# A change to a kernel

A Trainium2 kernel in raw Bass for eight cores. Each change is traced through the code before it is run; then its result is given, and at the end why.

## The inputs

From the reference program:

~~~python
kernel_name = 'mk_sandwich_d1_jaxref_1024_06d1b7'
~~~

The reference program's inputs, by name, type and shape, before any split over the cores:

~~~text
L0_attn_x: float32 [8, 2048, 1024]
L0_attn_in_proj_w: float32 [4096, 1024]
L0_attn_conv_w: float32 [2048, 1, 4]
L0_attn_conv_b: float32 [2048]
L0_attn_x_proj_w: float32 [33, 2048]
L0_attn_dt_proj_w: float32 [2048, 1]
L0_attn_dt_proj_b: float32 [2048]
L0_attn_A_log: float32 [2048, 16]
L0_attn_D: float32 [2048]
L0_attn_out_proj_w: float32 [1024, 2048]
L0_ffn_Wq: float32 [16, 1024, 64]
L0_ffn_Wk: float32 [16, 1024, 64]
L0_ffn_Wv: float32 [16, 8, 1024, 64]
L0_ffn_Wo: float32 [16, 8, 64, 1024]
L0_ffn_Wsel_v: float32 [16, 8, 1024]
L0_ffn_Wsel_o: float32 [16, 8, 1024]
L0_ffn_ln1_g: float32 [1024]
L0_ffn_ln1_b: float32 [1024]
L0_ffn_ln2_g: float32 [1024]
L0_ffn_ln2_b: float32 [1024]
L0_ffn_W1: float32 [1024, 4096]
L0_ffn_b1: float32 [4096]
L0_ffn_W2: float32 [4096, 1024]
L0_ffn_b2: float32 [1024]
~~~

## The kernel

This version passes the check below. Parts that the changes do not touch are left out, as marked.

~~~python
import numpy as np
import ml_dtypes
from contextlib import ExitStack
import concourse.bass as bass
import concourse.mybir as mybir
from concourse.bass_utils import run_bass_kernel_spmd
F32 = mybir.dt.float32
BF16 = mybir.dt.bfloat16
FP16 = mybir.dt.float16
AF = mybir.ActivationFunctionType
OP = mybir.AluOpType
AX = mybir.AxisListType
bf16 = ml_dtypes.bfloat16
S, D, DIN, NN = 2048, 1024, 2048, 16
ST, DC, KD = 16, 16, 8
TC, TW = 4, 512
HH, PP, EE, FF = 16, 64, 8, 4096
EPS = 1e-5
def _host_prep(inp):
# ... lines 20 to 29 left out
    for nm, key in [("convb", "L0_attn_conv_b"), ("dskip", "L0_attn_D"),
                    ("dtw", "L0_attn_dt_proj_w"), ("dtb", "L0_attn_dt_proj_b")]:
# ... lines 32 to 36 left out
    xp = np.asarray(inp["L0_attn_x_proj_w"], f)
# ... lines 38 to 75 left out
    for nm, key in [("lng1", "L0_ffn_ln1_g"), ("lnb1", "L0_ffn_ln1_b"),
                    ("lng2", "L0_ffn_ln2_g"), ("lnb2", "L0_ffn_ln2_b")]:
# ... lines 78 to 87 left out
def _build():
# ... lines 89 to 108 left out
    d_cosr = din("cosr", [128, S])
    d_sinr = din("sinr", [128, S])
# ... lines 111 to 116 left out
    d_w1b = nc.dram_tensor("w1b", [32, 128, 1024], BF16, kind="Internal").ap()
    d_w2b = nc.dram_tensor("w2b", [32, 128, 1024], BF16, kind="Internal").ap()
# ... lines 119 to 127 left out
    sbt = lambda name, shape, dt: es.enter_context(nc.sbuf_tensor(name, list(shape), dt))
# ... lines 129 to 132 left out
    c_id = sbt("c_id", [128, 128], BF16)
    c_id16 = sbt("c_id16", [128, 128], FP16)
    c_bT = sbt("c_bT", [128, 256], BF16)
    c_eps = sbt("c_eps", [128, 1], F32)
    xc_a = sbt("xc_a", [128, DC * S], BF16)
# ... lines 138 to 146 left out
    def mksem_after(new, old):
        semn[new], cnt[new] = semn[old], 0
        semb[new] = semb.get(old, 0) + cnt[old]
    mksem("qc", "ca", "qcx", *[f"ax{i}" for i in range(8)], *[f"bw{i}" for i in range(6)],
# ... lines 151 to 153 left out
    def inc(inst, name, k=1):
        inst.then_inc(semn[name], k)
        cnt[name] += k
        return cnt[name]
    def wge(eng, name, val):
        if val > 0:
            eng.wait_ge(semn[name], val + semb.get(name, 0))
    DMA_SEMS = set()
    def dma(eng, qname, out, in_):
        DMA_SEMS.add(qname)
        eng.dma_start(out=out, in_=in_).then_inc(semn[qname], 16)
        cnt[qname] += 16
        return cnt[qname]
# ... lines 167 to 172 left out
    sbd = lambda name, shape, dt: esSD.enter_context(nc.sbuf_tensor(name, list(shape), dt))
# ... lines 174 to 180 left out
    mid = sbd("mid", [128, 28 * TW], BF16)
# ... lines 182 to 187 left out
    diagB = [dgall[:, i * NN * 128:(i + 1) * NN * 128] for i in range(8)]
# ... lines 189 to 205 left out
    mksem("dtr0", "dtr1", "dd0", "dd1", "bx", "hp", "ysp", "uu", "ut", "ute", "sk", "dg", "hz",
          "ssr0", "ssr1", "xr0", "xr1", "ln", "lns", *CBS, "wo3",
          "wu", "tt", "te", "qe", "wr0", "wr1")
    NDI = TC * DC
    NG = NDI * NN
    NTOK = TC * 4
    chunk = lambda di: slice((di // DC) * TW, (di // DC + 1) * TW)
    xch = lambda di: xc_tile(di % DC)[:, chunk(di)]
    HT = S // 2
    wxt = ([dgall[:, (8 + j) * 1024:(9 + j) * 1024] for j in range(8)]
           + [w[:] for w in woD] + [srcbD[:]]
           + [xrD[:, 512 * j:512 * j + 512].bitcast(BF16) for j in range(2)] + [mid[:, 12320:13344]])
    WXS = [0, 1, 2, 2, 3, 3, 3, 3, 4, 4, 4, 4, 5, 5, 5, 5]
    xg = lambda i: (cb_sb if (i // 4) % 2 == 0 else dgall)[
        :, (i % 4) * 2048:(i % 4 + 1) * 2048].bitcast(F32)
    xng = [mid[:, 2 * TW * i:2 * TW * (i + 1)] for i in range(2)]
# ... lines 222 to 228 stand in the diff
    dpf = [sbd(f"dpf{j}", [128, DC], F32) for j in range(3)]
    dres = [sbd(f"dres{j}", [128, DC], F32) for j in range(2)]
    bnF = [sbd(f"bnF{i}", [128, 12], F32) for i in range(2)]
# ... lines 232 to 238 stand in the diff
    def bt_pe(t, h):
        wge(t, "xc", h + 1)
        wge(t, "ev", 16)
        for st in range(8):
            last = t.transpose(psTF[h][:, st * 16:(st + 1) * 16],
                               xp_sb[h][0:16, st * 128:(st + 1) * 128],
                               c_id[0:16, 0:16])
        inc(last, "bt")
    def xc_act(s, h):
        wge(s, "xp", h + 1)
        wge(s, "xc", inc(s.copy(xp_sb[h][0:65, :], psO[0:65, :]), "xc"))
# ... lines 250 to 257 stand in the diff
    for i in range(NTD):
        base = (i // 4 + 1) * DC * NN + 40 * (i % 4) + 16
        for k in range(16):
            ops.setdefault(base + 2 * k, []).append(("op", i, k))
        for nm, at in [("lnA", 33), ("xrm", 34), ("lnC", 36), ("lnD", 37), ("src", 39)]:
            ops.setdefault(base + at, []).append((nm, i, 0))
        gt = base + 43 + (7 - (base + 43)) % NN
        ops.setdefault(gt, []).append(("T", i, gt // NN))
        ops.setdefault(gt + 2, []).append(("Te", i, 0))
    for c in range(TC - 1):
        for m in range(16):
            g = (c + 1) * DC * NN + 188 + 4 * m
            ops.setdefault(g, []).append(("qk", c * 16 + m, 0))
            ops.setdefault(g + 1, []).append(("qk", c * 16 + m, 1))
            ops.setdefault(g + 3, []).append(("qke", c * 16 + m, 0))
    for g, nm in [(2, "xc"), (5, "bt"), (6, "be")]:
# ... lines 274 to 325 left out
    def rstd_act(s, b):
# ... lines 327 to 329 left out
        wge(s, "sf", inc(s.activation(nmD[b][:], nmD[b][:], AF.Identity,
                                      scale=rD[b][:, 0:1]), "sf"))
# ... lines 332 to 344 left out
    def op_act(s, nm, i):
# ... lines 346 to 354 left out
        elif nm == "src":
# ... lines 356 to 360 left out
            inc(s.activation(srcbD[:], xrD[:], AF.Identity, scale=rD[1][:, 0:1],
                             bias=nmD[1][:, 0:1]), "lns")
# ... lines 363 to 373 left out
    def dt_act(s, di):
# ... lines 375 to 378 left out
        wge(s, "sf", inc(s.activation(dt[:], dtr_b[(di // DC) % 2][:], AF.Exp,
                                      scale=c_dtw[:, di % DC:di % DC + 1],
                                      bias=c_dtb[:, di % DC:di % DC + 1]), "sf"))
# ... lines 382 to 404 left out
        for sb in range(4):
# ... lines 406 to 439 left out
    def diag_gp(gp, tc, sb, n2):
# ... lines 441 to 443 left out
        idb = bass.AP(c_id[:].tensor, c_id[:].offset, [c_id[:].ap[0], [0, 2], [1, 128]])
        bcol = bass.AP(c_bT[:].tensor, c_bT[:].offset + blk * 16 + n2 * 2,
                       [c_bT[:].ap[0], [1, 2], [0, 128]])
        inc(gp.tensor_tensor(o, idb, bcol, op=OP.mult), "dg")
    QS_CONST = 48
    HAL = []
    order = ([("bn", i) for i in range(6)] + [("rs", 0)] + [("xn", i) for i in range(4)]
             + [x for i in range(4) for x in (("T", i), ("Ev", i))]
             + [("bn", i) for i in range(6, 8)] + [("rs", 1)] + [("xn", i) for i in range(4, 8)]
             + [("bm", 0, 0)] + [x for i in range(4, 8) for x in (("T", i), ("Ev", i))]
             + [("bm", 0, 1)])
    extra = {3: [("bn", 8)], 4: [("bn", 9)], 5: [("bn", 10)], 6: [("bn", 11)],
             7: [("rs", 2)] + [("xn", i) for i in range(8, 12)] + [("bn", 12)],
             8: [("bn", 13)], 9: [("bn", 14), ("T", 8), ("T", 9), ("Ev", 8), ("Ev", 9)],
             10: [("bn", 15), ("T", 10), ("T", 11), ("Ev", 10), ("Ev", 11)],
# ... lines 459 to 465 stand in the diff
            order += [("bm", u, 0), ("bm", u, 1)]
# ... lines 467 to 475 stand in the diff
        for nm, *a in order:
            if nm == "T":
                i = a[0]
# ... lines 479 to 481 left out
                for k in range(8):
                    last = t.transpose(psTF[i % 2][:, k * 128:(k + 1) * 128],
                                       xng[i % 2][:, k * 128:(k + 1) * 128], c_id[:])
# ... lines 485 to 522 left out
    def _(s):
        wge(s, "qc", QS_CONST)
        wge(s, "sf", inc(s.activation(c_A, c_A, AF.Exp), "sf"))
        inc(s.activation(c_A, c_A, AF.Copy, scale=-1.0), "ca")
        for nm, *a in order:
            if nm == "rs":
# ... lines 529 to 532 left out
                wge(s, "sf", inc(s.activation(lvF[:, gs], var, AF.Ln, bias=c_eps[:]), "sf"))
                inc(s.activation(rF[:, gs], lvF[:, gs], AF.Exp, scale=-0.5), "rs")
            elif nm == "Ev":
                i = a[0]
                wge(s, "tn", i + 1)
                dst = bass.AP(act_a[:].tensor, act_a[:].offset + i * 128,
                              [act_a[:].ap[0], [S, 8], [1, 128]])
                inc(s.copy(dst, psTF[i % 2].rearrange("p (j c) -> p j c", j=8)), "ev")
            elif nm == "xs":
                u = a[0]
# ... lines 543 to 550 stand in the diff
                s.copy(x[:, 3:3 + HT], ps)
                if h == 0:
                    inc(s.copy(halF[:, 3 * m:3 * m + 3], ps[:, HT - 3:HT]), "sf")
                else:
                    wge(s, "sf", HAL[m])
                    s.copy(x[:, 0:3], halF[:, 3 * m:3 * m + 3])
                if h == 0:
                    HAL.append(cnt["sf"])
                inc(s.activation(caF[u % 2], ps, AF.Identity, scale=c_convw[:, 4 * m + 3:4 * m + 4],
                                 bias=c_convb[:, m:m + 1]), "t0")
            elif nm == "si":
# ... lines 562 to 567 stand in the diff
            elif nm == "be":
                be_act(s, 0)
            elif nm == "dt0":
# ... lines 571 to 573 left out
            elif nm == "ute0":
                ut_act(s, 0)
    @block.vector
    def _(v):
        wge(v, "qc", QS_CONST)
        v.memset(c_eps[:], EPS)
        src = c_dskip
        for j in range(3):
            wge(v, "vf", inc(v.tensor_copy(dpart[:], src), "vf"))
            wge(v, "vf", inc(v.tensor_copy(dpf[j][:], dpart[:]), "vf"))
            if j < 2:
                wge(v, "vf", inc(v.tensor_tensor(dres[j][:], src, dpf[j][:], op=OP.subtract),
                                 "vf"))
                src = dres[j][:]
        for dc in range(DC):
            for j in range(3):
                o = dc * 384 + j * 128
                last = v.tensor_scalar(ddA[:, o:o + 128], c_id[:], dpf[j][:, dc:dc + 1], None,
                                       op0=OP.mult)
        inc(last, "ddv")
        for nm, *a in order:
            if nm == "xn" and a[0] < 8:
# ... lines 596 to 598 left out
                    wge(v, "tn", i - 1)
                inc(v.tensor_scalar(xng[i % 2], xg(i), mvF[:, 2 * i:2 * i + 1], rF[:, i:i + 1],
                                    op0=OP.subtract, op1=OP.mult), "xn")
# ... lines 602 to 612 stand in the diff
                wge(v, f"ax{i % 8}", 16 * (i // 8 + 1))
                if i >= 2:
                    wge(v, "bn", i - 1)
                bn = bnF[i % 2]
                v.bn_stats(bn[:, 0:6], xg(i)[:, 0:512])
                wge(v, "vf", inc(v.bn_stats(bn[:, 6:12], xg(i)[:, 512:1024]), "vf"))
                inc(v.bn_aggr(mvF[:, 2 * i:2 * i + 2], bn[:]), "bn")
            elif nm == "cv":
# ... lines 621 to 627 stand in the diff
                for kk in range(3):
                    last = v.scalar_tensor_tensor(caF[u % 2], xsF[u % 2][:, kk:kk + HT],
                                                  c_convw[:, 4 * m + kk:4 * m + kk + 1],
                                                  caF[u % 2], op0=OP.mult, op1=OP.add)
                    if kk < 2:
                        wge(v, "vf", inc(last, "vf"))
                inc(last, "cv")
    @block.gpsimd
    def _(gp):
        for m in range(16):
            if m in (0, 2, 4):
                wge(gp, f"ax{(2, 5, 7)[m // 2]}", 16)
            dma(gp, f"bw{WXS[m]}", wxt[m], d_winpx[m])
            if m == 1:
                dma(gp, "qcx", xprojT_sb, d_xprojT)
        for nm, *a in order:
# ... lines 644 to 659 left out
        for dst, src in [(c_pk, d_cpk), (c_id, ident_bf), (c_id16, ident_16)]:
# ... lines 661 to 693 left out
    def _(s):
        for g in range(NG):
# ... lines 696 to 715 left out
            inc(s.activation(daD[g % NDA][:], dtD[di % 2][:], AF.Exp,
                             scale=c_A[:, dc * NN + n: dc * NN + n + 1]), "da")
# ... lines 718 to 785 left out
    def _(sync):
# ... lines 787 to 854 left out
        for tc in range(TC):
# ... lines 856 to 862 left out
        for _, _, fn, args in sorted(ev, key=lambda e: (e[0], e[1])):
            fn(*args)
    esSD.close()
# ... lines 866 to 873 stand in the diff
    big_a = sbt("big_a", [128, 16 * 1024], BF16)
    esGV = ExitStack()
    sbgv = lambda name, shape: esGV.enter_context(nc.sbuf_tensor(name, list(shape), BF16))
    gv_tm = sbgv("gv_tm", [128, S])
    gvo_f = sbgv("gvo_f", [128, S])
    c_sel = sbgv("c_sel", [128, 16 * 128])
    def wslots(u0, u1):
        if u0 < 16:
            ap = big_a[:, u0 * 1024:u1 * 1024]
        elif u0 < 32:
            ap = act_a[:, (u0 - 16) * 1024:(u1 - 16) * 1024]
        else:
            ap = xc_a[:, (u0 - 32) * 1024:(u1 - 32) * 1024]
        return ap.rearrange("p (u c) -> p u c", u=u1 - u0)
    wslot = lambda u: wslots(u, u + 1).squeeze(1)
    cosR = big_a[:, 0:4096].bitcast(F32)
    sinR = big_a[:, 4096:8192].bitcast(F32)
    rsc = [big_a[:, 8192 + j * 1024:9216 + j * 1024].bitcast(F32) for j in range(3)]
    nrm = big_a[0:16, 11264:15360].bitcast(F32)
# ... lines 893 to 904 left out
    patd = nc.inline_tensor(patnp, name="patN").ap()
    NSQ = 4
    esQ = ExitStack()
    sbq = lambda name, shape, dt: esQ.enter_context(nc.sbuf_tensor(name, list(shape), dt))
    psq = lambda name, shape, dt: esQ.enter_context(nc.psum_tensor(name, list(shape), dt))
# ... lines 910 to 920 left out
    c_pat = sbq("c_pat", [128, 6 * 16], BF16)
# ... lines 922 to 929 left out
    mhQ = wr[0:16, 12 * 1024:14 * 1024]
    psO2 = [psq(f"psO2_{i}", [128, 1024], F32) for i in range(2)]
    psSl = [psq(f"psSl{i}", [128, 512], F32) for i in range(2)]
# ... lines 933 to 949 stand in the diff
        wge(eng, "scv", NG)
        wge(eng, "hp", NG // 2)
        wge(eng, "ysp", NG // 2)
        wge(eng, "gy", NDI)
        wge(eng, "qe", QKE3)
        wge(eng, "te", 12)
        wge(eng, "ln", 36)
# ... lines 957 to 1004 stand in the diff
                    last = t.matmul(psSl[b % 2][:, j * 256:(j + 1) * 256],
                                    srcT(k)[:, st * 128:(st + 1) * 128],
# ... lines 1007 to 1009 left out
        elif nm == "op":
            i = a[0]
            if i >= 14:
                wge(t, "ln", 3 * (i - 2) + 2)
            for k in range(16):
                if i == 12 and k % 4 == 0:
                    wge(t, f"wr{k // 4}", 16)
                for hf in range(2):
                    last = t.matmul(psO2[i % 2][:, hf * 512:(hf + 1) * 512],
                                    xc_tile(k)[:, i * 128:(i + 1) * 128],
                                    wr[:, k * 1024 + hf * 512:k * 1024 + (hf + 1) * 512],
                                    start=(k == 0), stop=(k == 15))
# ... lines 1022 to 1029 stand in the diff
                if j == 0 and c >= 1:
                    wge(t, "ne" if part == 0 else "km", c)
                inc(t.matmul(psN[part][0:16, :], c_pat[:, PATOF[m] * 16:(PATOF[m] + 1) * 16],
                             sqQ[x % NSQ][:], start=(j == 0), stop=(j == 7)), "pt")
# ... lines 1034 to 1040 stand in the diff
                                   srQ[i % 2][:, k * 128:(k + 1) * 128], c_id[:])
            inc(last, "tt")
        elif nm == "qk":
            j = a[0]
            m = QKO[j]
            if j == 0:
                wge(t, "te", 16)
            wge(t, f"wq{m // 4}", 16)
            if j >= 4:
                wge(t, "qe", QKE3 + j - 3)
            for k in range(8):
                last = t.matmul(qkbank(j), wr[:, m * 1024 + k * 128:m * 1024 + (k + 1) * 128],
                                srcT(k)[:, cch(3)], start=(k == 0), stop=(k == 7))
            inc(last, "qk3")
    @block.tensor
    def _(t):
        d_done(t)
        for tok in order:
            q_pe(t, *tok)
    def rstdQ(s, b):
        wge(s, "sf", inc(s.activation(lvQ[b][:], mvQ[b][:, 1:2], AF.Ln, bias=c_eps[:]), "sf"))
        s.activation(rQ[b][:], lvQ[b][:], AF.Exp, scale=-0.5)
        wge(s, "sf", inc(s.activation(nmQ[b][:], mvQ[b][:, 0:1], AF.Copy, scale=-1.0), "sf"))
        wge(s, "sf", inc(s.activation(nmQ[b][:], nmQ[b][:], AF.Identity,
                                      scale=rQ[b][:, 0:1]), "sf"))
# ... lines 1066 to 1083 stand in the diff
            if b >= 2:
                wge(s, "tk", b - 1)
            s.copy(lgQ[b % 2][:], psSl[b % 2][:])
            inc(s.activation(sgQ[b % 2][:], psSl[b % 2][:], AF.Sigmoid), "sle")
        elif nm == "xrm":
            i = a[0]
            wge(s, "ln", 3 * i + 1)
            rstdQ(s, 0)
            wge(s, f"xr{i % 2}", 16 * (i // 2 + 1))
            inc(s.activation(xrQ[i % 2][:], xrQ[i % 2][:], AF.Identity,
                             bias=nmQ[0][:, 0:1]), "lns")
        elif nm == "src":
            i = a[0]
            wge(s, "ln", 3 * i + 3)
# ... lines 1098 to 1101 left out
            inc(s.activation(srQ[i % 2][:], xrQ[i % 2][:], AF.Identity, scale=rQ[1][:, 0:1],
                             bias=nmQ[1][:, 0:1]), "lns")
        elif nm == "Te":
            i = a[0]
            wge(s, "tt", i + 1)
            dst = bass.AP(act_a[:].tensor, act_a[:].offset + i * 128,
                          [act_a[:].ap[0], [S, 8], [1, 128]])
            inc(s.copy(dst, psT(i).bitcast(BF16).rearrange(
                "p (j c) -> p j c", j=8)), "te")
        elif nm == "qe":
            j = a[0]
            wge(s, "qk3", j + 1)
            inc(s.copy(role(QKO[j])[:, cch(3)], qkbank(j)), "qe")
# ... lines 1115 to 1120 stand in the diff
            inc(s.activation(mhQ, nrm, AF.Exp, scale=0.5, bias=nmk[0:16, :]), "mhr")
    @block.scalar
    def _(s):
# ... lines 1124 to 1144 stand in the diff
        inc(v.bn_aggr(mvQ[b][:], bnQ[:]), "ln")
    def q_dve(v, nm, *a):
        if nm == "rope":
            rope(v, *a)
        elif nm == "lnA":
            i = a[0]
            wge(v, "qo", i - 11)
            if i >= 13:
                wge(v, "ln", 3 * i)
            statsQ(v, psO2[i % 2], 0)
        elif nm == "lnC":
            i = a[0]
            wge(v, "lns", 2 * i + 1)
            inc(v.scalar_tensor_tensor(xrQ[i % 2][:], psO2[i % 2][:], rQ[0][:, 0:1],
                                       xrQ[i % 2][:], op0=OP.mult, op1=OP.add), "ln")
        elif nm == "lnD":
# ... lines 1161 to 1174 left out
            wge(v, "vf", inc(v.tensor_reduce(gm1[:], g8(lg[:]), axis=AX.X, op=OP.max), "vf"))
            wge(v, "vf", inc(v.tensor_tensor(g8(gsc[:]), g8(lg[:]), mb(gm1), op=OP.is_ge), "vf"))
            wge(v, "vf", inc(v.scalar_tensor_tensor(gsc[:], gsc[:], -1e30, lg[:],
                                                    op0=OP.mult, op1=OP.add), "vf"))
            wge(v, "vf", inc(v.tensor_reduce(gm2[:], g8(gsc[:]), axis=AX.X, op=OP.max), "vf"))
            wge(v, "vf", inc(v.tensor_tensor(g8(gsc[:]), g8(lg[:]), mb(gm2), op=OP.is_ge), "vf"))
# ... lines 1181 to 1191 left out
        elif nm == "km":
            c = a[0]
            wge(v, "pt", 16 * (c + 1))
            inc(v.tensor_reduce(kmx[0:16, c:c + 1], psN[1][0:16, :], axis=AX.X, op=OP.max), "km")
            if c == 3:
                wge(v, "km", 4)
                inc(v.tensor_reduce(nmk[0:16, :], kmx[0:16, :], axis=AX.X, op=OP.max), "km")
    @block.vector
    def _(v):
        d_done(v)
        for tok in order:
            q_dve(v, *tok)
    @block.gpsimd
    def _(gp):
        d_done(gp)
# ... lines 1207 to 1221 stand in the diff
                wge(sync, "lns", 2 * i - 2)
            dma(sync, f"xr{i % 2}", xrQ[i % 2][:], d_x[i * 128:(i + 1) * 128, :])
        def stores(i):
            wge(sync, "ln", 3 * i + 2)
            dma(sync, f"sx{i % 2}", d_x1sp[i * 128:(i + 1) * 128, :], xrQ[i % 2][:])
            wge(sync, "lns", 2 * i + 2)
# ... lines 1228 to 1233 stand in the diff
        xrq_ld(15)
        wge(sync, "qo", 4)
        for g in range(4):
# ... lines 1237 to 1241 left out
        dma(sync, "mh", d_mhat, mhQ)
    esQ.close()
    for new, old in zip([f"wl{j}" for j in range(16)],
                        [*CBS, *WOS, "dd0", "dd1", "dtr0", "dtr1"]):
        mksem_after(new, old)
# ... lines 1247 to 1265 left out
    mksem("vm", "sc", "ex", "av", "vp", "vv", "rl", "on", "one", "hq0", "hq1")
    NP, TP = 8, 256
    WLS = [f"wl{j}" for j in range(16)]
    mksem("gg", "om", "oa", "e1", "e2", "e3", "e5", "okp0", "okp1", "okp2", "okp3",
          "ok0", "ok1", "sr0", "sr1", "as0", "as1", "lnc")
    gix = lambda P, h, j: (P * HH + h) * 2 + j + 1
# ... lines 1272 to 1287 left out
    def om_dve(v, P, h):
        b = P // 2
        for j in range(2):
# ... lines 1291 to 1294 left out
            src = bass.AP(os_[:].tensor, os_[:].offset + h * 512 + (P % 2) * TP,
# ... lines 1296 to 1300 left out
    def ostk_ld(sync, b, h0, h1, sem):
        for hf in range(2):
            dma(sync, sem,
# ... lines 1304 to 1307 left out
    def _(gp):
        for nm in ("sx0", "sx1", "ssr0", "ssr1"):
# ... lines 1310 to 1315 left out
        for h in range(HH):
            if h >= 2:
                wge(gp, "vp", 16 * (h - 1))
            if h == 1:
                wge(gp, "sl", 8)
            dma(gp, f"fw{h % 2}", wvG[h % 2].rearrange("p (k c) -> p k c", k=8),
                d_wv[h].rearrange("k p c -> p k c"))
            for _ in range(3 if h >= 1 else 0):
                if casts:
                    dma(gp, *casts.pop(0))
    PCW, PCF = cnt["pcw"], cnt["pcf"]
    WV0 = cnt["fw0"] - 16 * 8
# ... lines 1328 to 1334 stand in the diff
            sem = f"hq{h % 2}"
# ... lines 1336 to 1342 stand in the diff
            src_k = [(role(4 + h // 8), (h % 8) * 16, 0, 16),
                     (role(6 + h // 8), (h % 8) * 16, 16, 16),
                     (role(12 + h // 4), (h % 4) * 32, 32, 32)]
            for dst, srcs in [(qT_aug[h % 2], src_q), (kT_aug[h % 2], src_k)]:
                for (srt, r0, d0, nr) in srcs:
                    dma(sync, sem, dst[d0:d0 + nr, :],
                        bass.AP(srt.tensor, srt.offset + r0 * srt.ap[0][0],
                                [[srt.ap[0][0], nr], [1, S]]))
            dma(sync, sem, qT_aug[h % 2][64:65, :], d_mhat[h:h + 1, :])
# ... lines 1352 to 1359 left out
        qk_ld(1)
        wge(sync, "gte", 8)
        dma(sync, "csel", c_sel[:], selpat)
# ... lines 1363 to 1369 stand in the diff
                o_spill(NQC * h - 1)
                if h + 1 < HH:
                    qk_ld(h + 1)
            if h == HH - 1:
                wge(sync, "vp", 16 * HH)
# ... lines 1375 to 1380 left out
            for qc in range(NQC - 1):
                o_spill(NQC * h + qc)
                if h == HH - 1 and qc == 0:
# ... lines 1384 to 1396 left out
    def _(t):
        wge(t, "qe", 64)
        def v_half(h, y):
            st, half = y // 2, y % 2
# ... lines 1401 to 1453 left out
        for x in range(NU + 2):
            if x == NU - 3:
                wge(t, "vm", 16 * HH)
                wge(t, "csel", 16)
                gates(t, 0, 0)
            if x < NU:
                scores(x)
                if x // UPH + 1 < HH:
# ... lines 1462 to 1465 left out
    def _(s):
        def recip(c):
            wge(s, "av", 8 * (c + 1))
            if c >= 2:
# ... lines 1470 to 1475 stand in the diff
                       psSl[b % 2][:, 0:128].bitcast(BF16)), "gte")
        for x in range(NU):
            wge(s, "sc", x + 1)
            if x >= NATT:
                wge(s, "av", x - NATT + 1)
            inc(s.activation(attT[x % NATT][:], psS[x % 2][:], AF.Exp, scale=0.125), "ex")
            if x % 8 == 3 and x >= 8:
                recip(x // 8 - 1)
# ... lines 1484 to 1492 stand in the diff
            gvap = bass.AP(gv_tm[:].tensor, gv_tm[:].offset + st * 128 + h * 8,
                           [gv_tm[:].ap[0], [0, 64], [1, 8]])
            vg = vgt[g % 2][:].rearrange("p (a e) -> p a e", e=8)
            inc(v.tensor_tensor(vg, psV[st % 2][:].rearrange("p (a e) -> p a e", e=8),
                                gvap, op=OP.mult), "vm")
            if st == 0 and h >= 2:
                wge(v, "av", UPH * (h - 1))
            wge(v, "vm", g + 1)
            with nc.allow_low_precision(reason="8-term expert sum, fp32 internal"):
                inc(v.tensor_reduce(v_aug[h % 2][:, st * 128:st * 128 + 64], vg,
                                    axis=AX.X, op=OP.add), "vv")
# ... lines 1504 to 1509 left out
        for st in range(16):
# ... lines 1511 to 1524 left out
    sbo = lambda name, shape, dt: esO.enter_context(nc.sbuf_tensor(name, list(shape), dt))
# ... lines 1526 to 1528 left out
    xO = [sbo(f"xO{i}", [128, D], F32) for i in range(2)]
# ... lines 1530 to 1536 left out
    mvO = sbo("mvO", [128, 2], F32)
    lvO = sbo("lvO", [128, 1], F32)
    rO = sbo("rO", [128, 1], F32)
    nmO = sbo("nmO", [128, 1], F32)
    psAcc = pso("psAcc", [128, 3 * 1024], F32)
    for new, old in zip(["ttH", "teH", "h1", "hr2", "h2", "f1", "f2", "f3", "f4", "f5", "f6", "fo",
# ... lines 1543 to 1545 left out
        mksem_after(new, old)
# ... lines 1547 to 1568 left out
    def evac_tr(s, i):
        wge(s, "ttH", i + 1)
        if i >= 4 and i % 4 == 0:
            wge(s, "h1", 32 * (i // 4))
        dst = alnT.rearrange("p (k c) -> p k c", k=8)[:, :, (i % 4) * 128:(i % 4 + 1) * 128]
        inc(s.copy(dst, psTr.rearrange("p (k c) -> p k c", k=8)), "teH")
# ... lines 1575 to 1623 left out
            inc(v.tensor_tensor(xO[b][:], xO[b][:], g1b[:], op=OP.mult), "vf")
# ... lines 1625 to 1630 left out
    def _(v):
# ... lines 1632 to 1634 left out
        for P in range(NP):
            for h in range(HH):
# ... lines 1637 to 1643 left out
                if P >= 1:
                    for tl, part in pieces.get(h, []):
                        epiO_v(v, 2 * (P - 1) + tl, part)
        for part in [1, 2, 4, 5]:
            epiO_v(v, 14, part)
        for part in [1, 2, 4, 5]:
            epiO_v(v, 15, part)
    def rstd(s, lv, mv, r, nm):
        wge(s, "sf", inc(s.activation(lv, mv[:, 1:2], AF.Ln, bias=c_eps[:]), "sf"))
# ... lines 1653 to 1671 stand in the diff
            if i >= 2:
                wge(sync, "e1", i - 1)
            dma(sync, f"sr{i % 2}", srcrl[i % 2][:], d_srcsp[i * 128:(i + 1) * 128, :])
# ... lines 1675 to 1677 left out
        def w_ld(j):
            wge(sync, "oa", oix(NP - 1, j, 1))
            src = d_w1b if j < 8 else d_w2b
            if j == 0:
                wge(sync, "pcf", PCF)
            dma(sync, WLS[j], wslots(4 * j, 4 * j + 4),
                src[(j % 8) * 4:(j % 8) * 4 + 4].rearrange("u p c -> p u c"))
        wge(sync, "on", NQC * HH)
# ... lines 1686 to 1775 left out
    def epiH_s(s, i, part):
        xb = xw[i % 2]
        if part == 0:
            wge(s, "f2", i + 1)
            rstd(s, lvH[:], mvH, rH[:], nmH[:])
            inc(s.activation(xb[:], xb[:], AF.Identity, scale=rH[:, 0:1],
                             bias=nmH[:, 0:1]), "f3")
            wge(s, "f3", i + 1)
        else:
            wge(s, "f4", i + 1)
            rstd(s, lvH[:], mvH, rH[:], nmH[:])
            inc(s.activation(xb[:], xb[:], AF.Identity, scale=rH[:, 0:1],
                             bias=nmH[:, 0:1]), "f5")
            wge(s, "f5", i + 1)
    @block.scalar
    def _(s):
        wge(s, "om", cnt["om"])
        for b in range(4):
            for m in range(32):
                gm = b * 32 + m
                wge(s, "h1", gm + 1)
                if b >= 1 and m == 0:
# ... lines 1798 to 1803 stand in the diff
                    epiH_s(s, 4 * b - 1, 1)
            for tl in range(4):
                if tl >= 1:
                    epiH_s(s, 4 * b + tl - 1, 0)
                if b < 3:
                    evac_tr(s, 4 * (b + 1) + tl)
# ... lines 1810 to 1831 left out
            wge(v, "vf", inc(v.tensor_tensor(xb[:], xb[:], g2b[:], op=OP.mult), "vf"))
            wge(v, "vf", inc(v.tensor_tensor(xb[:], xb[:], b2gb[:], op=OP.add), "vf"))
# ... lines 1834 to 1871 left out
        for nm in [n for n in cnt if n in DMA_SEMS]:
# ... lines 1873 to 1887 left out
~~~

## The check

Each version is built for the chip and then run in the instruction-level simulator with its race detector on. The run must end, and the outputs must be finite and agree with the reference within bounds. A version can fail by a data race, a semaphore race, a deadlock, NaN or inf, wrong values, a read of memory that it has not written, or a refusal by the build. The simulator fills memory that was never written with NaN and refuses most reads of bytes that still belong to an earlier tile.

## Change 1, to the kernel above

~~~diff
--- before.py
+++ after.py
@@ -222,7 +222,7 @@
     xsF = [midf(2048 + 2056 * i, 1028) for i in range(2)]
     caF = [midf(6160 + 2048 * i, 1024) for i in range(2)]
     xprojT_sb = mid[:, 10256:10256 + 16 * 65]
-    ddA = mid[:, 2048:2048 + DC * 384]
+    ddA = xc_a[:, 13 * S:16 * S]
     xp_sb = [mid[:, 11296:12320], sbd("xp_sb1", [128, HT], BF16)[:]]
     halF = sbd("halF", [128, 3 * DC], F32)
     dpart = sbd("dpart", [128, DC], BF16)
@@ -232,7 +232,6 @@
     mvF = sbd("mvF", [128, 2 * 16], F32)
     lvF = sbd("lvF", [128, 16], F32)
     rF = sbd("rF", [128, 16], F32)
-    bTF = sbd("bTF", [128, 64], F32)
     psTF = [psY[i][:].bitcast(BF16) for i in range(2)]
     psXA = [psXZ[:, 1024 * i:1024 * (i + 1)] for i in range(2)]
     hcols = lambda h: slice(h * HT, (h + 1) * HT)
@@ -250,8 +249,6 @@
         dma(s, "xps", d_xpd[:, hcols(h)], xp_sb[h][0:65, :])
     def be_act(s, h):
         wge(s, "bt", h + 1)
-        if h == 0:
-            s.copy(bTF[:], psTF[h][:, 0:64])
         inc(s.copy(c_bT[:, h * 128:(h + 1) * 128], psTF[h][:, 0:128]), "be")
     NTD = NTOK - 4
     ops = {}
@@ -459,7 +456,7 @@
              11: [("rs", 3)] + [("xn", i) for i in range(12, 16)] + [("wzc",)],
              13: [("T", 12), ("T", 13), ("Ev", 12), ("Ev", 13)],
              14: [("T", 14), ("T", 15), ("Ev", 14), ("Ev", 15)],
-             18: [("xc", 0)], 19: [("bt", 0)], 20: [("be", 0)], 21: [("dg0",)],
+             19: [("xc", 0)], 20: [("bt", 0)], 21: [("be", 0)], 22: [("dg0",)],
              27: [("dt0",), ("u0",)]}
     for u in range(32):
         if u > 0:
@@ -467,9 +464,10 @@
         order += [("xs", u)] + extra.get(u, []) + [("cv", u)]
         if u >= 1:
             order += [("si", u - 1)]
-        if u >= 2:
-            order += [("xp", u - 2)]
-    order += [("xp", 30), ("ut0",), ("si", 31), ("xp", 31), ("ute0",)]
+        lag = 3 if u < 20 else 4
+        if u >= lag and u != 20:
+            order += [("xp", u - lag)]
+    order += [("xp", 28), ("xp", 29), ("xp", 30), ("ut0",), ("si", 31), ("xp", 31), ("ute0",)]
     @block.tensor
     def _(t):
         wge(t, "qc", QS_CONST)
@@ -543,8 +541,6 @@
                 h, m = u // 16, u % 16
                 x, ps = xsF[u % 2], psXA[u % 2]
                 wge(s, "bm", u + 1)
-                if u == 0:
-                    wge(s, "ddw", 16)
                 if u >= 2:
                     wge(s, "cv", u - 1)
                     wge(s, "si", u - 1)
@@ -562,6 +558,8 @@
                 u = a[0]
                 h, m = u // 16, u % 16
                 wge(s, "cv", u + 1)
+                if u == 13:
+                    wge(s, "ddw", 16)
                 inc(s.activation(xc_tile(m)[:, hcols(h)], caF[u % 2], AF.Silu), "si")
             elif nm == "xc":
                 xc_act(s, 0)
@@ -602,11 +600,13 @@
             elif nm == "dg0":
                 wge(v, "be", 1)
                 wge(v, "xn", 16)
-                for n in range(NN):
-                    for sb in range(4):
-                        last = v.tensor_scalar(diagB[sb][:, n * 128:(n + 1) * 128], c_id[:],
-                                               bTF[:, sb * 16 + n:sb * 16 + n + 1], None,
-                                               op0=OP.mult)
+                for sb in range(4):
+                    idb = bass.AP(c_id[:].tensor, c_id[:].offset,
+                                  [c_id[:].ap[0], [0, NN], [1, 128]])
+                    bcol = bass.AP(c_bT[:].tensor, c_bT[:].offset + sb * 16,
+                                   [c_bT[:].ap[0], [1, NN], [0, 128]])
+                    last = v.tensor_tensor(diagB[sb].rearrange("p (n c) -> p n c", n=NN),
+                                           idb, bcol, op=OP.mult)
                 inc(last, "dg", 32)
             elif nm == "bn":
                 i = a[0]
@@ -621,7 +621,6 @@
                 u = a[0]
                 m = u % 16
                 if u == 0:
-                    wge(v, "ddw", 16)
                     v.memset(xsF[0][:, 0:3], 0.0)
                     wge(v, "vf", inc(v.memset(xsF[1][:, 0:3], 0.0), "vf"))
                 wge(v, "t0", u + 1)
@@ -866,8 +865,8 @@
     mksem("mh", "mhr", "fw0", "fw1", "os0", "os1", "csel", "eqr", "pat", "wsl",
           "qo", "qk3", "sl", "sle", "tk", "gt2", "gte", "sq", "pt", "ne", "km", "rp",
           "pcw", "pcf")
-    for new, old in zip(["wr2", "wr3", "wq0", "wq1", "wq2", "wq3"],
-                        [f"ax{i}" for i in range(6)]):
+    for new, old in zip(["wr2", "wr3", "wq0", "wq1", "wq2", "wq3", "rq", "gf"],
+                        [*[f"ax{i}" for i in range(6)], "sk", "dg"]):
         mksem_after(new, old)
     srcT = ln0T
     role = xc_tile
@@ -933,17 +932,19 @@
     psN = [psq(f"psN{i}", [128, 512], F32) for i in range(2)]
     PATOF = {0: 0, 1: 1, 2: 0, 3: 1, 8: 2, 9: 3, 10: 4, 11: 5,
              4: 0, 5: 1, 6: 0, 7: 1, 12: 2, 13: 3, 14: 4, 15: 5}
-    SQQ = [8, 9, 10, 11, 1, 3, 0, 2]
-    SQK = [12, 13, 14, 15, 5, 7, 4, 6]
-    sqlist = [(c, m) for c in range(TC) for m in SQQ + SQK]
+    SQM = [(0, 8), (0, 9), (0, 10), (0, 11), (1, 12), (1, 13), (1, 14), (1, 15),
+           (0, 1), (0, 3), (1, 5), (1, 7), (0, 0), (0, 2), (1, 4), (1, 6)]
+    sqlist = [(c, part, m) for c in range(TC) for part, m in SQM]
     QKO = [0, 2, 8, 9, 10, 11, 1, 3, 4, 6, 12, 13, 14, 15, 5, 7]
-    RPO = [(0, 0), (1, 0), (0, 1), (1, 1), (0, 2), (1, 2), (0, 3), (1, 3)]
+    RPO = [(0, c) for c in range(TC)]
     RPO = RPO + [(st_, c) for st_ in (2, 3) for c in range(TC)]
     RPS = [(0, 2), (4, 6), (1, 3), (5, 7)]
     rpix = {x: j + 1 for j, x in enumerate(RPO)}
     rope_of = {0: 0, 2: 0, 4: 1, 6: 1}
     cch = lambda c: slice(c * TW, (c + 1) * TW)
-    psT = lambda i: (psSl[i % 2][:] if i < 14 else psO2[i % 2][:, 0:512])
+    psT = lambda i: psO2[i % 2][:, (i - 12) // 2 * 512:((i - 12) // 2 + 1) * 512]
+    rscP = [gvo_f[:, j * 1024:(j + 1) * 1024].bitcast(F32) for j in range(2)]
+    rscP.append(big_a[:, 15360:16384].bitcast(F32))
     qkbank = lambda j: psO2[(j % 4) // 2][:, (j % 2) * 512:(j % 2 + 1) * 512]
     QKE3 = 16 * (TC - 1)
     def d_done(eng):
@@ -957,48 +958,34 @@
         wge(eng, "lns", 24)
         for nm in ("sx0", "sx1", "ssr0", "ssr1"):
             wge(eng, nm, 16 * 6)
-    order = [("sq4", 0), ("rope", 0, 0), ("op", 12), ("sq4", 1), ("pat4", 0), ("pat4", 1),
-             ("lnq", 0), ("rope", 1, 0), ("lnA", 12), ("op", 13), ("xrm", 12), ("sq4", 2),
-             ("lnC", 12), ("lnD", 12), ("pat4", 2), ("src", 12), ("sq4", 3), ("op", 14),
-             ("lnA", 13), ("xrm", 13), ("rope", 0, 1), ("lnC", 13), ("lnD", 13), ("pat4", 3),
-             ("km", 0), ("src", 13), ("sq4", 4), ("op", 15), ("pat4", 4), ("T", 12), ("Te", 12),
-             ("lnA", 14), ("xrm", 14), ("rope", 1, 1), ("lnC", 14), ("lnD", 14), ("src", 14),
-             ("T", 13), ("Te", 13), ("lnA", 15), ("xrm", 15), ("sq4", 5), ("pat4", 5),
-             ("lnq", 1), ("lnC", 15), ("lnD", 15), ("sel", 0), ("sel", 1), ("T", 14), ("Te", 14),
-             ("src", 15), ("T", 15), ("Te", 15), ("rope", 0, 2), ("selE", 0), ("selE", 1),
-             ("rope", 1, 2), ("tk", 0), ("tk", 1)]
-    x = 6
+    order = [("op", 12), ("sq4", 0), ("sq4", 1), ("sq4", 2), ("lnA", 12), ("op", 13),
+             ("xrm", 12), ("lnC", 12), ("lnD", 12), ("pat4", 0), ("pat4", 1), ("pat4", 2),
+             ("src", 12), ("lnA", 13), ("op", 14), ("xrm", 13), ("lnC", 13), ("lnD", 13),
+             ("src", 13), ("sel", 0), ("sel", 1), ("op", 15), ("lnA", 14), ("xrm", 14),
+             ("lnC", 14), ("T", 12), ("Te", 12), ("lnD", 14), ("src", 14), ("lnA", 15),
+             ("xrm", 15), ("lnC", 15), ("T", 13), ("Te", 13), ("lnD", 15), ("src", 15),
+             ("T", 14), ("Te", 14), ("T", 15), ("Te", 15), ("selE", 0), ("selE", 1),
+             ("ropeP", 0), ("ropeP", 1), ("ropeP", 2), ("ropeP", 3)]
+    sq = lambda x: [("sq4", x), ("pat4", x)]
+    more = {0: [("tk", 0), ("sel", 2), ("sel", 3)], 1: [("selE", 2), ("tk", 1), ("selE", 3)],
+            2: [("rope", 0, 0), ("sel", 4)], 3: [("tk", 2), ("sel", 5)] + sq(3),
+            4: [("lnq", 0), ("km", 0), ("selE", 4)], 5: [("tk", 3), ("selE", 5), ("sel", 6)] + sq(4),
+            6: [("rope", 0, 1), ("sel", 7)] + sq(5), 7: [("tk", 4), ("selE", 6)] + sq(6),
+            8: sq(7) + [("lnq", 1), ("km", 1)], 9: [("tk", 5), ("selE", 7)] + sq(8),
+            10: [("rope", 0, 2)] + sq(9), 11: [("tk", 6)] + sq(10),
+            12: sq(11) + [("lnq", 2), ("km", 2)], 13: [("tk", 7)] + sq(12),
+            14: [("rope", 0, 3)], 15: sq(13) + sq(14) + sq(15) + [("lnq", 3), ("km", 3), ("mh",)]}
     for j in range(16):
-        order += [("qk", j), ("qe", j)]
-        if j == 1:
-            order += [("rope", 0, 3)]
-        if j == 9:
-            order += [("rope", 1, 3)]
-        if j in (3, 8):
-            b = 2 if j == 3 else 4
-            order += [("sel", b), ("sel", b + 1), ("selE", b), ("selE", b + 1),
-                      ("tk", b), ("tk", b + 1)]
-        if j % 2 == 1 and x < 12:
-            order += [("sq4", x), ("pat4", x)]
-            if x == 7:
-                order += [("km", 1)]
-            if x == 9:
-                order += [("lnq", 2)]
-            if x == 11:
-                order += [("km", 2)]
-            x += 1
-    order += [("sq4", 12), ("pat4", 12), ("sel", 6), ("sq4", 13), ("pat4", 13), ("lnq", 3),
-              ("sel", 7), ("sq4", 14), ("pat4", 14), ("sq4", 15), ("pat4", 15), ("km", 3),
-              ("mh",), ("selE", 6), ("selE", 7), ("tk", 6), ("tk", 7)]
+        order += [("qk", j), ("qe", j)] + more[j]
     def q_pe(t, nm, *a):
         if nm == "sel":
             b = a[0]
             if b == 0:
                 wge(t, "wsl", 32)
-            if b < 2:
-                wge(t, "te", 13 + b)
-            else:
+            if b >= 2:
                 wge(t, "sle", b - 1)
+            if b >= 6:
+                wge(t, "te", 16)
             for j in range(2):
                 st = 2 * b + j
                 for k in range(8):
@@ -1022,8 +1009,8 @@
             inc(last, "qo")
         elif nm == "pat4":
             for x in range(4 * a[0], 4 * a[0] + 4):
-                c, part, j = x // 16, (x // 8) % 2, x % 8
-                m = sqlist[x][1]
+                c, part, m = sqlist[x]
+                j = [y for p_, y in SQM if p_ == part].index(m)
                 wge(t, "sq", x + 1)
                 if x == 0:
                     wge(t, "pat", 16)
@@ -1034,7 +1021,7 @@
         elif nm == "T":
             i = a[0]
             wge(t, "lns", 2 * i + 2)
-            wge(t, "ln", 3 * i + 2)
+            wge(t, "ln", 3 * (14 + i % 2) + 2)
             ps = psT(i).bitcast(BF16)
             for k in range(8):
                 last = t.transpose(ps[:, k * 128:(k + 1) * 128],
@@ -1066,18 +1053,18 @@
     def q_act(s, nm, *a):
         if nm == "sq4":
             for x in range(4 * a[0], 4 * a[0] + 4):
-                c, m = sqlist[x]
+                c, part, m = sqlist[x]
                 if x >= NSQ:
                     wge(s, "pt", x - NSQ + 1)
                 if m in rope_of:
-                    wge(s, "rp", rpix[(rope_of[m], c)])
+                    wge(s, "rp" if part == 0 else "rq", c + 1)
                 if c == 3:
                     wge(s, "qe", QKE3 + QKO.index(m) + 1)
                 inc(s.activation(sqQ[x % NSQ][:], role(m)[:, cch(c)], AF.Square), "sq")
         elif nm == "lnq":
             c = a[0]
-            wge(s, "pt", 16 * c + 8)
-            inc(s.activation(nrm[:, cch(c)], psN[0][0:16, :], AF.Ln), "ne")
+            wge(s, "pt", 16 * c + 16)
+            inc(s.copy(nrm[:, cch(c)], psN[0][0:16, :]), "ne")
         elif nm == "selE":
             b = a[0]
             wge(s, "sl", b + 1)
@@ -1115,6 +1102,7 @@
         elif nm == "mh":
             wge(s, "km", 5)
             wge(s, "ne", 4)
+            wge(s, "sf", inc(s.activation(nrm, nrm, AF.Ln), "sf"))
             wge(s, "sf", inc(s.activation(nmk[0:16, :], nmk[0:16, :], AF.Ln), "sf"))
             wge(s, "sf", inc(s.activation(nmk[0:16, :], nmk[0:16, :], AF.Copy, scale=0.5), "sf"))
             wge(s, "qk3", 16)
@@ -1124,21 +1112,23 @@
         d_done(s)
         for tok in order:
             q_act(s, *tok)
-    def rope(v, st_, c):
+    def rope_ops(eng, st_, c, sc, sem, done):
         a, b2 = (role(m)[:, cch(c)] for m in RPS[st_])
         if c == 3:
             for m in RPS[st_]:
-                wge(v, "qe", QKE3 + QKO.index(m) + 1)
-        wge(v, "eqr", 32)
+                wge(eng, "qe", QKE3 + QKO.index(m) + 1)
+        wge(eng, "eqr", 32)
+        inc(eng.tensor_tensor(sc[0], a, cosR[:, cch(c)], op=OP.mult), sem)
+        inc(eng.tensor_tensor(sc[1], a, sinR[:, cch(c)], op=OP.mult), sem)
+        wge(eng, sem, inc(eng.tensor_tensor(sc[2], b2, sinR[:, cch(c)], op=OP.mult), sem))
+        wge(eng, sem, inc(eng.tensor_tensor(a, sc[0], sc[2], op=OP.subtract), sem))
+        wge(eng, sem, inc(eng.tensor_tensor(sc[0], b2, cosR[:, cch(c)], op=OP.mult), sem))
+        inc(eng.tensor_tensor(b2, sc[1], sc[0], op=OP.add), done)
+    def rope(v, st_, c):
         if st_ >= 2:
             wge(v, "sq", 64)
         wge(v, "rp", rpix[(st_, c)] - 1)
-        inc(v.tensor_tensor(rsc[0], a, cosR[:, cch(c)], op=OP.mult), "vf")
-        inc(v.tensor_tensor(rsc[1], a, sinR[:, cch(c)], op=OP.mult), "vf")
-        wge(v, "vf", inc(v.tensor_tensor(rsc[2], b2, sinR[:, cch(c)], op=OP.mult), "vf"))
-        wge(v, "vf", inc(v.tensor_tensor(a, rsc[0], rsc[2], op=OP.subtract), "vf"))
-        wge(v, "vf", inc(v.tensor_tensor(rsc[0], b2, cosR[:, cch(c)], op=OP.mult), "vf"))
-        inc(v.tensor_tensor(b2, rsc[1], rsc[0], op=OP.add), "rp")
+        rope_ops(v, st_, c, rsc, "vf", "rp")
     def statsQ(v, src, b):
         v.bn_stats(bnQ[:, 0:6], src[:, 0:512])
         wge(v, "vf", inc(v.bn_stats(bnQ[:, 6:12], src[:, 512:1024]), "vf"))
@@ -1207,15 +1197,17 @@
         for m in range(2):
             dma(gp, "wsl", wselQ[:].rearrange("p (k c) -> p k c", k=8)[:, :, m * 128:(m + 1) * 128],
                 d_wsel[m].rearrange("p (k c) -> p k c", k=8))
+        for nm, *a in order:
+            if nm == "ropeP":
+                wge(gp, "rq", a[0])
+                rope_ops(gp, 1, a[0], rscP, "gf", "rq")
     @block.sync
     def _(sync):
         d_done(sync)
+        dma(sync, "pat", c_pat[:], patd)
         for g in (2, 3):
             dma(sync, f"wr{g}", wr[:, g * 4096:(g + 1) * 4096].rearrange("p (u c) -> p u c", u=4),
                 d_woutb[4 * g:4 * g + 4].rearrange("u p c -> p u c"))
-        dma(sync, "eqr", cosR, d_cosr)
-        dma(sync, "eqr", sinR, d_sinr)
-        dma(sync, "pat", c_pat[:], patd)
         def xrq_ld(i):
             if i >= 14:
                 wge(sync, f"sx{i % 2}", 16 * (i // 2))
@@ -1228,6 +1220,8 @@
             dma(sync, f"ssr{i % 2}", d_srcsp[i * 128:(i + 1) * 128, :], srQ[i % 2][:])
         xrq_ld(12)
         xrq_ld(13)
+        dma(sync, "eqr", cosR, d_cosr)
+        dma(sync, "eqr", sinR, d_sinr)
         stores(12)
         xrq_ld(14)
         stores(13)
@@ -1328,7 +1322,8 @@
     @block.sync
     def _(sync):
         wge(sync, "mh", 16)
-        wge(sync, "rp", 8)
+        wge(sync, "rp", 4)
+        wge(sync, "rq", 4)
         wge(sync, "qe", 64)
         wge(sync, "qk3", 16)
         def qk_ld(h):
@@ -1336,7 +1331,7 @@
             if h >= 2:
                 wge(sync, "sc", UPH * (h - 1))
             if h == 8:
-                wge(sync, "rp", 16)
+                wge(sync, "rp", 12)
             src_q = [(role(0 + h // 8), (h % 8) * 16, 0, 16),
                      (role(2 + h // 8), (h % 8) * 16, 16, 16),
                      (role(8 + h // 4), (h % 4) * 32, 32, 32)]
@@ -1363,7 +1358,7 @@
         for h in range(HH):
             if h == 12:
                 wge(sync, "pcw", PCW)
-                wge(sync, "rp", 16)
+                wge(sync, "rp", 12)
                 for j in range(4):
                     wo_ld(j)
             if h >= 1:
@@ -1470,6 +1465,7 @@
                 wge(s, "on", c - 1)
             wge(s, "sf", inc(s.activation(lnl[c % 2][:], psP[c % 2][64:128, :], AF.Ln), "sf"))
             inc(s.activation(rli[c % 2][:], lnl[c % 2][:], AF.Exp, scale=-1.0), "rl")
+        wge(s, "rq", 4)
         for b in range(8):
             wge(s, "gt2", b + 1)
             inc(s.copy(gvo_f[:, b * 256:(b + 1) * 256],
@@ -1484,9 +1480,10 @@
         recip(NU // 8 - 1)
     @block.vector
     def _(v):
-        wge(v, "tk", 8)
         def v_evac(h, st):
             g = 16 * h + st
+            if h == 0 and st % 2 == 0:
+                wge(v, "tk", st // 2 + 1)
             wge(v, "vp", g + 1)
             if g >= 2:
                 wge(v, "vv", g - 1)
@@ -1653,19 +1650,20 @@
         s.activation(r, lv, AF.Exp, scale=-0.5)
         wge(s, "sf", inc(s.activation(nm, mv[:, 0:1], AF.Copy, scale=-1.0), "sf"))
         wge(s, "sf", inc(s.activation(nm, nm, AF.Identity, scale=r), "sf"))
+    def epiO_s(s, i):
+        wge(s, "e2", i + 1)
+        if i >= 1:
+            wge(s, "e3", i)
+        rstd(s, lvO[:], mvO, rO[:], nmO[:])
+        inc(s.activation(xO[i % 2][:], xO[i % 2][:], AF.Identity, scale=rO[:, 0:1],
+                         bias=nmO[:, 0:1]), "e3")
     @block.scalar
     def _(s):
-        for i in range(16):
-            if i == 14:
-                wge(s, "om", gix(5, HH - 1, 1))
-                for k in range(4):
-                    evac_tr(s, k)
-            wge(s, "e2", i + 1)
-            if i >= 1:
-                wge(s, "e3", i)
-            rstd(s, lvO[:], mvO, rO[:], nmO[:])
-            inc(s.activation(xO[i % 2][:], xO[i % 2][:], AF.Identity, scale=rO[:, 0:1],
-                             bias=nmO[:, 0:1]), "e3")
+        for i in range(14):
+            epiO_s(s, i)
+        wge(s, "om", gix(5, HH - 1, 1))
+        for k in range(4):
+            evac_tr(s, k)
     @block.sync
     def _(sync):
         def src_ld(i):
@@ -1798,6 +1796,8 @@
                     wge(s, "h2", W2DONE(b - 1))
                 inc(s.activation(hidt(m), psH1[gm % 3][:], AF.Relu,
                                  bias=c_b1[:, m:m + 1]), "hr2")
+                if b == 0 and m in (2, 6):
+                    epiO_s(s, 14 + m // 6)
                 if b >= 1 and m == 3:
                     epiH_s(s, 4 * b - 1, 0)
                 if b >= 1 and m == 7:
~~~

### Trace

1. Hunks in order.
- `ddA` moves from `mid` to `xc_a[:, 13*S:16*S]`.
- `bTF` and its copy are removed.
- `xc/bt/be/dg0` shift one unit later, and `xp` lag becomes 3, then 4.
- The `ddw` wait moves from `xs 0` and `cv 0` to `si 13`.
- `dg0` becomes four broadcast `tensor_tensor` ops.
- New semaphores `rq`, `gf` sit after `sk`, `dg`.
- `SQM`, `RPO`, `psT` and `rscP` (`gvo_f`, `big_a` tail) are redefined.
- The Q-phase `order` is rewritten; `sel`, `pat4`, `T`, `sq4`, `lnq`, `mh` waits are edited.
- `rope_ops` is shared by Vector and GpSimd; the `pat`/`eqr` loads move.
- `rp` thresholds become 4 and 12, with `rq` 4 added.
- `tk` waits become per-`st`.
- `epiO_s` 14 and 15 move into the H block.

2. `ddA` size: 3·2048 = 6144 columns, and `DC*384` = 6144. Rows 13..15 of `xc_a` are first overwritten by `si` with m=13, 14, 15. `if u == 13: wge(s, "ddw", 16)` precedes all three on ScalarE. Does the dropped wait leave `xsF`/`caF` exposed? They lie in `mid`, which `ddA` no longer occupies. Closed.

3. The `xp` schedule. u=3..19 gives xp 0..16, u=20 gives none, u=21..31 gives 17..27, and then 28, 29, 30, 31 follow. All 32 appear once. `("xc",0)` at u=19 stands after xp 15 (u=18) and before xp 16 (same u, appended later), so the evacuation of `psO` keeps its place in the list between the halves. `bt` 20, `be` 21, `dg0` 22 keep their order. PE's xp 15 needs si 15, placed at u=16, so there is no cycle.

4. `dg0`: `idb` is [128,16,128] with step 0 over n. `bcol` starts at `sb*16`, step 1 over n, 0 over c. The output `diagB[sb]` is 2048 wide and viewed (16,128). Column sb·16+n equals the old `bTF` index. `be` is raised by the copy that writes `c_bT`, and `wge(v, "be", 1)` precedes. Both inputs are full-partition SBUF bf16, so they share a quadrant. The amount 32 is unchanged.

5. New semaphores. `mksem_after` bases `rq` on `sk` and `gf` on `dg`. Could late old increments satisfy new waits? Thresholds include the complete old count, and `d_done(gp)` waits `scv`, `gy`, `hp`, `ysp` at their ends. The lines producing `sk` are left out. Nothing printed shows an increment after `d_done`.

6. GpSimd rope. Operands are `role(4)`, `role(6)`, `cosR`, `sinR` and `rscP`, all SBUF, hence legal as to memory space: the Trainium skill's PSUM page bars GpSimd from PSUM. `rscP[0..1]` fill `gvo_f` 0:2048, each 512 F32. `rscP[2]` is `big_a` 15360:16384. `nrm` ends at 15360 and `rsc` ends at 11264, so printed views are disjoint. The first three products raise `gf` to 3 and the wait is for 3, so overwriting `a` is safe. The subtract raises it to 4 and is awaited before `sc[0]` is reused. The next product is awaited at 5. The final add raises `rq`, and the next trip waits `rq` = c. Chunk 3 waits `QKE3+9` and `QKE3+10`, the evacuations of m=4 and 6. `eqr` 32 covers the tables.

7. Does later use of `gvo_f` collide? ScalarE has `wge(s, "rq", 4)` before its first `gvo_f` copy. `sync` also waits `rq` 4 before its loads. Closed on the printed lines.

8. Squares. `sq4 3` covers m=0, 2, 4, 6 of c=0 and waits `rp` 1, `rq` 1; `rope(0,0)` stands in `more[2]`, the square in `more[3]`. Middle: `sq4 7` needs `rp` 2, with rope(0,1) in `more[6]` and the square in `more[8]`. Last: `sq4 15` needs `rp` 4, with rope(0,3) in `more[14]`. Part 0 j runs over 8,9,10,11,1,3,0,2 and part 1 over 12..15,5,7,4,6. Each of the `psN` banks gets one start and one stop. At c=1, x=16 waits `ne` 1 and x=20 waits `km` 1, both from `more[4]`. `lnq` now waits pt 16c+16, past the part-0 stop at offset 13.

9. Start of the Q order. ScalarE's `sq4 1` waits pt 1..4 from `pat4 0`, which PE reaches after `op 12`, `op 13`. Neither op depends on ScalarE's `xrm`. `op 14` needs ln 38, from `lnC 12`, which needs lns 25 from `xrm 12`, placed after `sq4 2`; `pat4 2` precedes `op 14` on PE. No cycle.

10. Transposes. T12 uses `psO2[0][0:512]`, T14 its second bank, T13 and T15 those of `psO2[1]`. T12 and T14 wait ln 44 (`lnC 14`, the last reader of `psO2[0]`); T13 and T15 wait ln 47. `srQ[0]` is rewritten by `src 14` after `Te 12` on ScalarE, and `srQ[1]` by `src 15` after `Te 13`. `lnC 15` needs lns 31 from `xrm 15`, before `Te 13`. `qk 0` waits te 16. Closed.

11. Gating. `psSl` no longer holds transposes, so dropping te for b<2 is sound: st 0..3 are covered by `d_done`'s te 12. b=2..5 read st 4..11, also covered. b=6 waits te 16. `sel 4` waits sle 3 (`selE 2`, earlier), and `sel 7` waits sle 6 (`selE 5`). `selE 5` needs tk 4, and `tk 3` needs sle 4. `selE 7` needs tk 6, just before it in `more[9]`. No loop.

12. `mh`: ScalarE waits `ne` 4, then takes `Ln` in place with an `sf` wait before the Exp. Values equal the old per-chunk logs.

13. `rp` totals: `RPO` now holds 4+8 = 12 and the thresholds 4 and 12 agree. The callers for st_ 2 and 3 are left out, so an index into `RPO` cannot be checked.

14. `v_evac`: at h=0, st=2b waits tk b+1, and `tk b` writes st 2b, 2b+1. By st 14 the wait is 8, so later heads are covered. Does early `vgt` writing touch Q scratch? The Vector queue ends with `km 3`, after pt 64, so the squares have been consumed. `nmk`'s last ScalarE read is ordered less strongly than before, since sle 8 now comes before `mh`. Its allocation is left out.

15. Tail. `14 + m // 6` gives 14 at m=2 and 15 at m=6. The e3 waits are 14 and 15, e2 15 and 16. Vector's `epiO_v` for 14, 15 stands before its H block and depends on no h1 in print. PE would need hr2 to continue, and the old code also ran `evac_tr` before tile 14. Is `xO` or `rO` reused by an H tensor before then? The close of `esO` and the H allocations are left out; nothing printed shows an overlap.

16. Weighing: no printed line gives a failure. The riskiest new access is GpSimd's rope scratch in `gvo_f`, closed by `wge(s, "rq", 4)`. After it come the deferred `epiO_s` reads of `xO` and the lost sle 8 ordering, both resting on hidden allocation. The forecast is a pass.

Verdict before the run: it passes the check (chance of passing: 69 in 100).

### Result

The version passed the check. It also gave the right result on a Trainium2 chip.

## Why change 1 passed

A near version deadlocked:

~~~text
DeadlockException: Deadlock detected!
simulate(): machine quiescent with 5 timeline(s) still parked — deadlock:
  Core 0: DVE waits for PE, PE waits for ACT, ACT waits for DVE.
  Core 0: DVE is stuck at I-24751 (EventSemaphore, just before kernel.py:1185): pt (Sem203) is 28 and must be >= 32. PE I-24092 (Matmult, kernel.py:1019) would add 1, but comes 1 instruction after I-24091, where PE is stuck; 35 more instructions would add to it.
[cut]
~~~

From that version to this one:

~~~diff
--- before.py
+++ after.py
@@ -972,5 +972,5 @@
             4: [("lnq", 0), ("km", 0), ("selE", 4)], 5: [("tk", 3), ("selE", 5), ("sel", 6)] + sq(4),
             6: [("rope", 0, 1), ("sel", 7)] + sq(5), 7: [("tk", 4), ("selE", 6)] + sq(6),
-            8: [("selE", 7)] + sq(7) + [("lnq", 1), ("km", 1)], 9: [("tk", 5)] + sq(8),
+            8: sq(7) + [("lnq", 1), ("km", 1)], 9: [("tk", 5), ("selE", 7)] + sq(8),
             10: [("rope", 0, 2)] + sq(9), 11: [("tk", 6)] + sq(10),
             12: sq(11) + [("lnq", 2), ("km", 2)], 13: [("tk", 7)] + sq(12),
~~~

The tightest place is the gating work threaded among the squares in `more`. In `selE` with b = 7, ScalarE runs `wge(s, "tk", b - 1)`, so it needs tk 6. The token `("tk", 5)` supplies the sixth increment. Each engine follows `order` in sequence, so Vector must be able to reach that token without help from anything ScalarE issues after `selE 7`.

The near version put `("selE", 7)` first in entry 8, while `("tk", 5)` stood in entry 9. ScalarE parks on tk 6 before `sq4 7`. PE, in `pat4 7`, needs sq 29 for x = 28. Vector stands at `km 1`, where `wge(v, "pt", 16 * (c + 1))` asks for 32, and `tk 5` comes only after it. The message shows this state: pt is 28 and must be >= 32, and DVE waits for PE, PE for ACT, ACT for DVE. It does not print ScalarE's semaphore; tk follows from the code.

In the passing version entry 8 begins with `sq(7)` and entry 9 is `[("tk", 5), ("selE", 7)] + sq(8)`. ScalarE issues `sq4 7`, pt reaches 32, `km 1` completes, and `tk 5` runs. The body of `tk` is left out; by the pattern step 11 gives (`tk 3` needs sle 4) it needs sle 6, which `selE 5` gave in entry 5. The deciding rule, in-order waits on each engine, comes from the code and the message.

The trace in hindsight. The forecast was right. Step 11 decided it with "`selE 7` needs tk 6, just before it in `more[9]`". That is exactly the order the near version broke. Step 8 supplied the other half, with `sq4 7` in entry 8, though it did not join it to the Vector wait of `km 1` for pt 32. Steps 5, 13, 14 and 15 rested partly on left-out lines: the increments of `sk`, the callers of `rope` for 2 and 3, the allocation of `nmk`, and the H allocations. The pass, on the simulator and on the chip, settles that none of these made this version fail.

To carry over. When work is interleaved in one shared token list that every engine walks in order, check for each moved token that the token supplying its wait comes earlier in the list, or that its engine can reach it without anything issued after the moved one.
